# A change to a kernel

A Trainium2 kernel in raw Bass. Each change is traced through the code before it is run; then its result is given, and at the end why.

## The inputs

From the reference program:

~~~python
kernel_name = 'mk_gnn_preln_d1_gnn_r32_8099e9'
~~~

The reference program's inputs, by name, type and shape:

~~~text
x: float32 [50000, 128]
src: int32 [50000]
dst: int32 [50000]
edge_attr_128: float32 [50000, 128]
edge_type_8: int32 [50000]
L0_gnn_weight: float32 [2, 8, 128, 128]
L0_gnn_root: float32 [2, 128, 128]
L0_gnn_bias: float32 [2, 128]
L0_gnn_bn_gamma: float32 [2, 128]
L0_gnn_bn_beta: float32 [2, 128]
~~~

## The kernel

This version passes the check below. Parts that the changes do not touch are left out, as marked.

~~~python
import math
import concourse.bass as bass
from concourse import mybir
from contextlib import ExitStack
P = 128
FP32 = mybir.dt.float32
I32 = mybir.dt.int32
U32 = mybir.dt.uint32
BF16 = mybir.dt.bfloat16
ALU = mybir.AluOpType
ACT = mybir.ActivationFunctionType
BN_EPS = 1e-5
LN_EPS = 1e-5
def wait(eng, sem, value):
    if value > 0:
        eng.wait_ge(sem, value)
class Chain:
    def __init__(self, eng, sem):
        self.eng, self.sem, self.count = eng, sem, 0
# ... lines 20 to 24 left out
    def link(self, instruction):
        self.mark(instruction)
        self.join()
def gnn_kernel(nc, x, src, dst, edge_attr, edge_type, weight, root, bias, gamma, beta, out):
    N, D = x.shape
    E = src.shape[0]
    L, R = weight.shape[0], weight.shape[1]
    assert D == P and edge_attr.shape == (E, D) and L == 2
    CW = 8
    F = -(-N // (P * CW)) * CW
    FE = F
    NC = F // CW
    PV = N - (P - 1) * F
    CR = P * CW
# ... lines 39 to 45 left out
    T = P - 1
    H = 4
    W4 = H * D
    NT = -(-E // T)
    NTP = -(-NT // P) * P
    NB = NTP // P
    NG = -(-NT // H)
    FULLB = NT // P
    assert NB == FULLB + 1 and T * (P * FULLB) + T < E
# ... lines 55 to 66 stand in the diff
    KEPT = 38
# ... lines 68 to 79 stand in the diff
    assert 2 * (NE - 1) + 3 < NG - 1
    ARENA = KEPT * CW * D
    def tiles(g):
        return [s * NG + g for s in range(H) if s * NG + g < NT]
    ORDER = [(g, t) for g in range(NG) for t in tiles(g)]
    assert sorted(t for g, t in ORDER) == list(range(NT)) and tiles(0) == [s * NG for s in range(H)]
# ... lines 86 to 88 left out
    with ctx:
        def sb(name, shape, dt=FP32):
            return ctx.enter_context(nc.sbuf_tensor(name, shape, dt))
        def sem(name):
            return ctx.enter_context(nc.semaphore(name))
        def dram(name, shape):
            return nc.dram_tensor(name, shape, FP32, kind="Internal").ap()
        h1_tab = dram("h1_rows", [P * F, D])
        hn_tab = dram("hn_rows", [P * F, D])
        acc = [dram(f"acc_{l}", [P * F + NTP * P, D]) for l in range(L)]
# ... lines 99 to 115 left out
        def early(shape, dt=FP32):
            return part("arena", arena, shape, dt)
        def setup(shape, dt=FP32):
            return part("chunk", chunk_mem, shape, dt)
        ident = sb("ident", [P, P])
# ... lines 121 to 124 left out
        root_sb = sb("root_sb", [P, L * D])
        vec = sb("vec", [P, 6])
        bn_col = sb("bn_col", [P, L, 2])
        bn_b = sb("bn_b", [P, 2, D])
# ... lines 129 to 139 left out
        zeros = early([P, ZW])
# ... lines 141 to 164 left out
        through = sb("through", [P, 2])
# ... lines 166 to 168 left out
        MK = 3
# ... lines 170 to 192 left out
        MT = 4
        mt = early([P, MT, W4])
        rows_b = early([P, NB * P // 2])[:, :].bitcast(BF16).rearrange("p (b e) -> p b e", b=NB)
        iota_f = early([P, P])
        iota_i = setup([P, P], I32)
        ident_b = early([P, P // 2])[:, :].bitcast(BF16)
        mk = mk_mem.rearrange("p (s r n) -> p s r n", s=MK, r=R - 1)
        flags_from = used["arena"]
        sm = early([P, SM, W4])
# ... lines 202 to 208 stand in the diff
        is_type = arena[:, flags_from:flags_from + R * FE].rearrange("p (r e) -> p r e", r=R)
        both = [mk_mem[:, a * NB * (P + 1):a * NB * (P + 1) + FE] for a in range(3)]
        both += [mk_mem[:, 3 * NB * (P + 1) + NB * P + a * (NB * P + 4):][:, 0:FE] for a in range(R - 3)]
        st6 = sb("st6", [P, CW, 6])
        mv = sb("mv", [P, CW, 2])
        ve = sb("ve", [P, CW])
# ... lines 215 to 217 left out
        xc = chunk_mem[:, 0:SLOTS * CW * D].rearrange("p (s c d) -> p s c d", s=SLOTS, d=D)
        ac = chunk_mem[:, SLOTS * CW * D:2 * SLOTS * CW * D].rearrange("p (s c d) -> p s c d", s=SLOTS, d=D)
        ht = sb("ht", [P, 2, CW * D])
        spare = sb("spare", [P, 2, CW * D])
        eh = spare[:, :, :].rearrange("p a (b c d) -> p (a b) c d", b=2, d=D)
# ... lines 223 to 226 left out
        brs = sb("brs", [P, 1])
        mean_b = sb("mean_b", [P, 1])
# ... lines 229 to 250 stand in the diff
            return mem[:, s, :, :].rearrange("p c d -> p (c d)")
        def sums_at(c):
            k = c - KEPT
            if k < 0:
                return kept[:, c, :]
            if k < SPILLED + 2:
                return spare[:, k % 2, :]
            if c < NC - SLOTS:
                return flat_chunk(xc, place(1, c + 2))
            return flat_chunk(ac, c % SLOTS)
# ... lines 261 to 264 left out
        def x_last(c):
            s = c % SLOTS
            if s < 2:
                return xc[:, place(1, NC - 2 + s), :, :]
            return ht[:, s - 2, :].rearrange("p (c d) -> p c d", d=D)
        def pb(name):
            return ctx.enter_context(nc.psum_tensor(name, [P, W4], FP32))
        ps_t = [pb("ps_t0"), pb("ps_t1")]
        ps_y = [pb("ps_y0"), pb("ps_y1")]
# ... lines 274 to 279 stand in the diff
        consts = sem("consts")
        blank = sem("blank")
        src_in = sem("src_in")
        tm_in = sem("tm_in")
# ... lines 284 to 290 stand in the diff
        cols_ready = sem("cols_ready")
        cols_ps = sem("cols_ps")
# ... lines 293 to 307 left out
        cnt_got = sem("cnt_got")
        inv_ready = sem("inv_ready")
# ... lines 310 to 316 stand in the diff
        sd_ready = sem("sd_ready")
# ... lines 318 to 322 left out
        tr_ps = sem("tr_ps")
# ... lines 324 to 334 left out
        joined = sem("joined")
# ... lines 336 to 347 stand in the diff
        nve_ready = sem("nve_ready")
        nsd_ready = sem("nsd_ready")
        nrs_ready = sem("nrs_ready")
        nh_ready = sem("nh_ready")
        hT_ps = sem("hT_ps")
        hT_ready = sem("hT_ready")
        own_ps = sem("own_ps")
        sum_ready = sem("sum_ready")
        h1_out = [sem(f"h1_out{s}") for s in range(SLOTS)]
        sT_ps = sem("sT_ps")
        stat_read = sem("stat_read")
        keep_ready = sem("keep_ready")
# ... lines 360 to 363 left out
        bn_ready = sem("bn_ready")
        bnb_ps = sem("bnb_ps")
        bnb_ready = sem("bnb_ready")
# ... lines 367 to 374 left out
        def row_dma(eng, tile, a, c, semaphore, load):
            n = row_parts(c)[-1][1]
            far = bass.AP(a.tensor, c * CR * D, [[CW * D, n], [1, CW * D]]).rearrange("p (c d) -> p c d", d=D)
            for lo, hi in row_parts(c):
                o, i = (tile[lo:hi], far[lo:hi]) if load else (far[lo:hi], tile[lo:hi])
                eng.dma_start(o, i).then_inc(semaphore, 16)
        def table_dma(eng, tile, a, c, semaphore, load):
            far = bass.AP(a.tensor, c * CR * D, [[CW * D, P], [1, CW * D]])
            near = tile.rearrange("p c d -> p (c d)")
            o, i = (near, far) if load else (far, near)
            eng.dma_start(o, i).then_inc(semaphore, 16)
        def half_rows(k):
            return EARLY[k // 2] * CR + (k % 2) * H
        def rows_of(g):
            return len(tiles(g)) if early_half(g) is None else 2 * H
# ... lines 390 to 402 stand in the diff
            return gg % NG % RING[gg // NG]
        def got_count(gg):
            return 16 * sum(len(tiles(k % NG)) for k in range(gg + 1) if hb_slot(k) == hb_slot(gg))
        def tiles_done(gg, ring):
            return sum(len(tiles(k % NG)) for k in range(gg % ring, gg + 1, ring))
        def chunk_uses(c):
            return c // SLOTS + 1
# ... lines 410 to 420 left out
        def _(sp):
# ... lines 422 to 443 left out
            def edge_rows(g, l):
                gg = l * NG + g
                wait(sp, t_ready, gg - XB + 1)
                for lo, hi, j, w, e in xb_parts(g):
                    far = bass.AP(edge_attr.tensor, e * D, [[D, hi - lo], [T * NG * D, w], [1, D]])
                    sp.dma_start(xb[lo:hi, gg % XB, j:j + w, :], far).then_inc(xb_in[gg % XB], 16)
# ... lines 450 to 453 left out
            sp.dma_start(bass.AP(inv_tab.tensor, 1, [[F, P], [1, F]]), inv[:, :]).then_inc(inv_out, 16)
            sp.wait_ge(inv_out, 32)
            sp.dma_start(tm_inv[:, 0:FULLB, :], bass.AP(inv_tab.tensor, 0, [[T, P], [T * P, FULLB], [1, P]])).then_inc(tminv_in, 16)
            sp.dma_start(tm_inv[0:REST, FULLB, :], bass.AP(inv_tab.tensor, T * P * FULLB, [[T, REST], [1, P]])).then_inc(tminv_in, 16)
            def half_out(k):
# ... lines 459 to 530 stand in the diff
                    sp.wait_ge(spill_out[k % 2], 16 * len(range(k % 2, SPILLED, 2)))
                    sp.wait_ge(fT_ps, 2 * (k + 1))
                    sp.dma_start(kept[:, k, :], spill[:, k * CW * D:(k + 1) * CW * D]).then_inc(spill_in[k % 2], 16)
            for s in range(SLOTS):
                last = max(k for k in range(NC) if k % SLOTS == s)
                sp.wait_ge(f_out[s], 16 * sum(len(row_parts(k)) for k in range(s, NC, SLOTS)))
        @block.gpsimd
        def _(pool):
# ... lines 539 to 559 left out
            def scatter(g, t, l, add):
                gg = l * NG + g
                if t == g:
                    pool.wait_ge(ob_ready, gg + 1)
                if t // NG == 2 and g + 4 < NG:
                    pool.wait_ge(tr_ps, gg + 5)
                how = {"compute_op": ALU.add, "bounds_check": N - 1, "oob_is_err": False} if add else {}
                pool.indirect_dma_start(out=acc[l], out_offset=at(idx_t[:, t:t + 1]), in_=ob[:, gg % OB, t // NG, :],
                                        in_offset=None, **how).then_inc(scat_out[gg % OB], 16)
            def scatter_alone(g, t, l):
# ... lines 570 to 573 left out
                elif gg > 0:
                    pool.wait_ge(scat_out[(gg - 1) % OB], 16 * tiles_done(gg - 1, OB))
                scatter(g, t, l, True)
# ... lines 577 to 582 stand in the diff
                    pool.wait_ge(scat_out[s], 16 * tiles_done(last, OB))
                pool.wait_ge(join_at_ready, 1)
                pool.wait_ge(join_ready, l + 1)
                pool.indirect_dma_start(out=acc[l], out_offset=at(join_at[:, 0:1]), in_=join_sum[:, :], in_offset=None,
                                        bounds_check=N - 1, oob_is_err=False, compute_op=ALU.add).then_inc(joined, 16)
            pool.wait_ge(src_ready, 1)
            for g, t in ORDER[:gathers_before(0, 0)]:
                gather(g, t, 0)
# ... lines 591 to 597 stand in the diff
                            last = max(k for k in range(NC) if k % SLOTS == s)
# ... lines 599 to 605 stand in the diff
                        put(g, t, l)
                    join_streams(l)
            pool.wait_ge(flag_ready, 1)
            unsorted = pool.value_load(flag_i[0:1, 0:1], min_val=0, max_val=1)
            with pool.If(unsorted > 0):
                pool.wait_ge(cidx_ready, 1)
                pool.wait_ge(counts_zero, 16 * CZ)
                for j in range(FE):
                    wait(pool, counted, 16 * j)
                    pool.indirect_dma_start(out=key_count, out_offset=at(add_i[:, j:j + 1]), in_=in_tile[:, j:j + 1],
                                            in_offset=None, compute_op=ALU.add).then_inc(counted, 16)
                pool.wait_ge(counted, 16 * FE)
                for j in range(FE):
                    pool.indirect_dma_start(out=total[:, j:j + 1], out_offset=None, in_=key_count,
# ... lines 620 to 626 stand in the diff
            own = Chain(dve, dve_own)
# ... lines 628 to 634 left out
            v.memset(zeros[:, :], 0.0).then_inc(blank, 1)
# ... lines 636 to 782 left out
            def flat(ap):
                return ap.rearrange("p c d -> p (c d)")
# ... lines 785 to 832 left out
            def same_node(g, l):
# ... lines 834 to 837 left out
                for t in tiles(g):
                    c = slice(t // NG * D, (t // NG + 1) * D)
                    ins = v.tensor_scalar(sm[:, gg % SM, c], iota_f[:, :], ikey_t[:, t:t + 1], inv_t[:, t:t + 1],
                                          ALU.is_equal, ALU.mult)
                ins.then_inc(s_ready, 1)
# ... lines 843 to 851 left out
                dve.sem_inc(join_set, 1)
# ... lines 853 to 858 stand in the diff
                        join_plan()
# ... lines 860 to 873 left out
                def row_stats(c):
                    if c in HELD:
                        dve.wait_ge(held_in, 16 * sum(len(row_parts(k)) for k in HELD))
                    else:
                        dve.wait_ge(xc_in[place(0, c)], rows_count(0, c))
                    for j in range(CW):
                        own.mark(v.bn_stats(st6[:, j, :], rows_at(0, c)[:, j, :]))
                    own.join()
                    for j in range(CW):
                        own.mark(v.bn_aggr(mv[:, j, :], st6[:, j, :]))
                    own.join()
                    v.tensor_scalar(ve[:, :], mv[:, :, 1], LN_EPS, None, ALU.add).then_inc(nve_ready, 1)
                def row_scales(c):
                    u = late_chunks(c)
                    wait(dve, nh_ready, u - 1)
# ... lines 889 to 908 stand in the diff
                            dve.wait_ge(sT_ps, c + 1)
                            rows = ps_s[q][:, :]
                        else:
                            dve.wait_ge(keep_ready, 2 * c + q + 1)
# ... lines 913 to 927 stand in the diff
                v.tensor_scalar(bsd[:, :], bmv[:, 1:2], BN_EPS, None, ALU.add).then_inc(bn_var, 1)
                own.link(v.tensor_tensor(mean_b[:, :], bmv[:, 0:1], vec[:, 3 * l:3 * l + 1], ALU.add))
# ... lines 930 to 932 left out
                own.link(v.tensor_tensor(bn_col[:, l, 0:1], brs[:, :], vec[:, 3 * l + 1:3 * l + 2], ALU.mult))
                v.scalar_tensor_tensor(bn_col[:, l, 1:2], dev_b[:, :], bn_col[:, l, 0:1], vec[:, 3 * l + 2:3 * l + 3],
# ... lines 935 to 942 stand in the diff
                for q in range(2):
                    dve.wait_ge(fT_ps, 2 * c + q + 1)
                    rows = flat(x_last(c)[:, q * H:q * H + H, :])
                    v.tensor_tensor(rows, rows, ps_t[q][:, :], ALU.add).then_inc(f_ready, 1)
        @block.scalar
        def _(act):
            a_ = nc.scalar
            act.wait_ge(blank, 3)
            for l in range(L):
# ... lines 952 to 956 left out
                act.dma_start(root_sb[:, l * D:(l + 1) * D], root[l]).then_inc(params_in, 16)
            act.dma_start(bass.AP(inv_tab.tensor, 0, [[1, 1], [1, 1]]), zeros[0:1, 0:1]).then_inc(inv_out, 16)
            act.wait_ge(idx_in, 16 * 8)
# ... lines 960 to 966 stand in the diff
                b = min(n, a + ZW)
                act.dma_start(counts[:, a:b], zeros[:, 0:b - a]).then_inc(counts_zero, 16)
            def root_of(g):
                w = rows_of(g)
                act.wait_ge(ve_ready, g + 1)
                a_.activation(sd[:, 0:w], ve[:, 0:w], ACT.Sqrt).then_inc(sd_ready, 1)
            def normalised(g):
                act.wait_ge(rs_ready, g + 1)
                k = early_half(g)
                if k is not None:
                    for j in range(H):
                        row = eh[:, k % ES, j, :]
                        ins = a_.activation(row, row, ACT.Relu, scale=rstd[:, g % 2, H + j:H + j + 1],
                                            bias=nmr[:, g % 2, H + j:H + j + 1])
                    ins.then_inc(eh_ready, 1)
                for j in range(len(tiles(g))):
                    row = hb[:, hb_slot(g), j, :]
                    ins = a_.activation(row, row, ACT.Relu, scale=rstd[:, g % 2, j:j + 1], bias=nmr[:, g % 2, j:j + 1])
# ... lines 985 to 999 left out
            def carry(g, l):
# ... lines 1001 to 1004 left out
                if g == 0:
                    a_.activation(to, zeros[0:1, 0:w * D], ACT.Copy).then_inc(carried, 1)
                else:
                    act.wait_ge(o_ps, sums_done(l, g - 1))
                    a_.activation(to, ps_o[(gg - 1) % 2][0:1, 0:w * D], ACT.Copy).then_inc(carried, 1)
            def sums_out(g, l):
# ... lines 1011 to 1013 left out
                if gg >= OB:
# ... lines 1015 to 1029 stand in the diff
                        message(i + 1, l)
                    if l == 0 and i + 3 < NG:
# ... lines 1032 to 1035 left out
                        sums_out(i - 2, l)
                    if 0 <= i - 1 < NG:
# ... lines 1038 to 1061 stand in the diff
                    for j in range(CW):
                        row = rows_at(0, c)[:, j, :]
                        ins = a_.activation(row, row, ACT.Relu, scale=rstd[:, u % 2, j:j + 1], bias=nmr[:, u % 2, j:j + 1])
                    ins.then_inc(nh_ready, 1)
                def store_sums(c):
                    s = c % SLOTS
                    act.wait_ge(sum_ready, 2 * c + 2)
                    table_dma(act, ac[:, s, :, :], h1_tab, c, h1_out[s], False)
                def keep_sums(c):
                    for q in range(2):
                        act.wait_ge(sT_ps, NC + c + 1)
                        k = c - KEPT
# ... lines 1074 to 1101 stand in the diff
                    if spilled(c):
                        act.wait_ge(spill_in[(c - KEPT) % 2], 16 * ((c - KEPT) // 2 + 1))
                    sums = sums_last(c)
                    for q in range(2):
                        part_ = sums[:, q * W4:(q + 1) * W4]
                        a_.activation(part_, part_, ACT.Identity, scale=bn_col[:, 1, 0:1], bias=bn_col[:, 1, 1:2]).then_inc(aff_ready, 1)
# ... lines 1108 to 1112 left out
        def _(pe):
            te = nc.tensor
            def on_all(to, col):
                return te.matmul(to, col.to_broadcast([P, P]), ident[:, :], start=True, stop=True)
# ... lines 1117 to 1174 left out
            def products(g, j, l):
# ... lines 1176 to 1179 left out
                if j == 0:
                    pe.wait_ge(mk_ready, gg + 1)
                    wait(pe, yb_ready, gg - 1)
                for r in range(R - 1):
                    te.matmul(ps_y[gg % 2][:, c], mk[:, gg % MK, r, c], w_sb[l][:, r * D:(r + 1) * D], start=r == 0, stop=False)
                last = te.matmul(ps_y[gg % 2][:, c], mt[:, gg % MT, c], w_sb[l][:, (R - 1) * D:R * D], start=False, stop=True)
                if j == len(tiles(g)) - 1:
                    last.then_inc(y_ps, 1)
            def node_sums(g, l):
                gg = l * NG + g
                pe.wait_ge(s_ready, gg + 1)
                pe.wait_ge(carried, gg + 1)
                wait(pe, ob_ready, gg - 1)
# ... lines 1193 to 1222 stand in the diff
                            types(i + 2, l)
                            turn(i + 2, l)
                    if i >= 1:
                        node_sums(i - 1, l)
                    if l == 0 and i == 10:
                        pe.wait_ge(join_set, 1)
                        te.matmul(ps_t[1][0:J, 0:1], join_to[:, :], ones[0:1, 0:1], start=True, stop=True).then_inc(join_to_ps, 1)
                pe.wait_ge(ob_ready, (l + 1) * NG)
                for s in range(J):
# ... lines 1232 to 1285 stand in the diff
                    pe.wait_ge(aff_ready, 2 * c + q + 1)
                    wait(pe, f_ready, 2 * (c - 1) + q + 1)
                    for j in range(H):
                        a = (q * H + j) * D
                        last = te.transpose(ps_t[q][:, j * D:(j + 1) * D], sums[:, a:a + D], ident[:, :])
                    last.then_inc(fT_ps, 1)
# ... lines 1292 to 1308 left out
~~~

## The check

Each version is built for the chip and then run in the instruction-level simulator with its race detector on. The run must end, and the outputs must be finite and agree with the reference within bounds. A version can fail by a data race, a semaphore race, a deadlock, NaN or inf, wrong values, a read of memory that it has not written, or a refusal by the build. The simulator fills memory that was never written with NaN and refuses most reads of bytes that still belong to an earlier tile.

## Change 1, to the kernel above

~~~diff
--- before.py
+++ after.py
@@ -55,12 +55,12 @@
     REST = NT - FULLB * P
     ENDW = E - (T * (NT - 1) - 1)
     HB, XB, SM, OB = 20, 4, 3, 4
-    LEAD, LAST_LEAD = (20, 9), 7
+    LEAD, LAST_LEAD = (20, 24), 7
     SLOTS = 4
     AHEAD = 2
-    RING = (HB, 9)
+    RING = (HB, HB + 4)
+    IN = SLOTS + 2
     HELD = [6 * i + 6 for i in range(8)]
-    OWN_FIRST = [3 * i + 2 for i in range(9)]
     ZW = 14 * D
     ZN = F * D // ZW
     CZ = -(-((KEYS + P) // P) // ZW)
@@ -68,12 +68,7 @@
     EARLY = [c for c in range(NC) if c % 2 == 1]
     NE = 2 * len(EARLY)
     ES = 4
-    ROWS = [[c for c in range(NC) if c not in (HELD, OWN_FIRST)[l]] for l in range(2)]
-    NR = [len(ROWS[l]) for l in range(2)]
-    def own_half(g):
-        k = (g - 6) // 4
-        return k if g >= 6 and (g - 6) % 4 == 0 and k < 2 * len(OWN_FIRST) else None
-    assert 6 + 4 * 2 * len(OWN_FIRST) <= NG
+    ROWS = [c for c in range(NC) if c not in HELD]
     def early_half(g):
         k = g // 2 - 1
         return k if g % 2 == 1 and 0 <= k < NE else None
@@ -202,7 +197,7 @@
         yb = early([P, 2, H, D])
         ob = early([P, OB, H, D])
         hb_from = used["arena"]
-        hb = early([P, HB, H, D])
+        hb = early([P, RING[1], H, D])
         assert flags_from + R * FE <= used["arena"]
         tm_inv = ob[:, OB - 1, :, :]
         assert flags_from + R * FE <= used["arena"] - NB * P and NB == H
@@ -229,22 +224,20 @@
         dev_b = sb("dev_b", [P, 1])
         kept = arena[:, 0:KEPT * CW * D].rearrange("p (k n) -> p k n", k=KEPT)
         assert used["arena"] <= ARENA and used["chunk"] <= 2 * SLOTS * CW * D, used
-        OWN_PLACES = 7
-        assert hb_from + RING[1] * W4 <= (KEPT - OWN_PLACES) * CW * D and len(OWN_FIRST) <= OWN_PLACES + 2
-        def own_at(i):
-            if i < OWN_PLACES:
-                return kept[:, KEPT - OWN_PLACES + i, :]
-            return spare[:, i - OWN_PLACES, :]
-        assert all(c < KEPT - OWN_PLACES + i for i, c in enumerate(OWN_FIRST[:OWN_PLACES])) and all(c < KEPT for c in OWN_FIRST)
         HELD_SLOTS = [k for k in range(NG - HB, NG) if k % HB % 2 == 0 and k % HB + 1 < HB][:len(HELD)]
         assert len(HELD_SLOTS) == len(HELD)
         def place(l, c):
-            return ROWS[l].index(c) % SLOTS
+            return ROWS.index(c) % SLOTS if l == 0 else c % SLOTS
         def rows_at(l, c):
             if l == 0 and c in HELD:
                 k = HELD_SLOTS[HELD.index(c)] % HB
                 return hb[:, k:k + 2, :, :].rearrange("p s c d -> p (s c) d")
             return xc[:, place(l, c), :, :]
+        def acc_at(l, c):
+            if l == 0:
+                return ac[:, c % SLOTS, :, :]
+            s = c % IN
+            return ac[:, s, :, :] if s < SLOTS else ht[:, s - SLOTS, :].rearrange("p (c d) -> p c d", d=D)
         SPILLED = NC - KEPT - 2 - 2 - SLOTS
         assert SPILLED > 0 and SPILLED + 2 <= KEPT
         def flat_chunk(mem, s):
@@ -274,6 +267,12 @@
         ps_o = [pb("ps_o0"), pb("ps_o1")]
         ps_s = [pb("ps_s0"), pb("ps_s1")]
         ps_turn, ps_type = ps_t[0], ps_s
+        def turn_banks(l, c):
+            return (ps_t, ps_s)[l * (c % 2)]
+        def own_banks(l, c):
+            return (ps_o, ps_y)[l * (c % 2)]
+        def sum_banks(l, c):
+            return (ps_s, ps_o, ps_y)[l * (c % 3)]
         pool_own = sem("pool_own")
         dve_own = sem("dve_own")
         dve_slow = sem("dve_slow")
@@ -284,7 +283,7 @@
         idx_in = sem("idx_in")
         params_in = sem("params_in")
         counts_zero = sem("counts_zero")
-        acc_zero = [sem("acc_zero0"), sem("acc_zero1")]
+        acc_zero = sem("acc_zero")
         flag_ps = sem("flag_ps")
         falls_ready = sem("falls_ready")
         flag_ready = sem("flag_ready")
@@ -310,7 +309,7 @@
         inv_out = sem("inv_out")
         tminv_in = sem("tminv_in")
         inv_ps = sem("inv_ps")
-        got = [sem(f"got{s}") for s in range(HB)]
+        got = [sem(f"got{s}") for s in range(max(RING))]
         xb_in = [sem(f"xb_in{s}") for s in range(XB)]
         scat_out = [sem(f"scat_out{s}") for s in range(OB)]
         ve_ready = sem("ve_ready")
@@ -336,12 +335,10 @@
         ob_ready = sem("ob_ready")
         xc_in = [sem(f"xc_in{s}") for s in range(SLOTS)]
         held_in = sem("held_in")
-        own_in = [sem("own_in0"), sem("own_in1")]
-        ownT_ps = sem("ownT_ps")
-        ownT_ready = sem("ownT_ready")
-        first_ps = sem("first_ps")
-        first_ready = sem("first_ready")
         ac_in = [sem(f"ac_in{s}") for s in range(SLOTS)]
+        own_ready = sem("own_ready")
+        own_out = [sem(f"own_out{s}") for s in range(SLOTS)]
+        sum_in = [sem(f"sum_in{s}") for s in range(IN)]
         eh_in = [sem(f"eh_in{s}") for s in range(ES)]
         eh_out = [sem(f"eh_out{s}") for s in range(ES)]
         eh_ready = sem("eh_ready")
@@ -390,13 +387,11 @@
         def late_chunks(c):
             return sum(1 for k in range(c) if k not in EARLY)
         def rows_count(l, c):
-            before = ROWS[0] if l == 1 else ROWS[0][:ROWS[0].index(c) + 1]
+            before = ROWS if l == 1 else ROWS[:ROWS.index(c) + 1]
             n = sum(16 if k in EARLY else 16 * len(row_parts(k)) for k in before if place(0, k) == place(l, c))
-            return n if l == 0 else n + 16 * (ROWS[1].index(c) // SLOTS + 1)
+            return n if l == 0 else n + 16 * (c // SLOTS + 1)
         def turned_count(l, c):
-            if l == 0:
-                return c + 1
-            return NC + sum(1 for k in ROWS[1] if k <= c)
+            return l * NC + c + 1
         def slot_uses(gg, ring):
             return gg // ring + 1
         def hb_slot(gg):
@@ -459,72 +454,66 @@
                 sp.wait_ge(eh_ready, k + 1)
                 sp.dma_start(bass.AP(hn_tab.tensor, half_rows(k) * D, [[CW * D, P], [1, H * D]]),
                              eh[:, k % ES, :, :].rearrange("p c d -> p (c d)")).then_inc(eh_out[k % ES], 16)
-            for l in range(L):
-                for n in range(NG):
-                    if l > 0 or n >= 2:
-                        edge_rows(n, l)
-                    k = early_half(n + 2)
-                    if l == 0 and k is not None:
-                        wait(sp, eh_out[k % ES], 16 * (k // ES))
-                        sp.dma_start(eh[:, k % ES, :, :], bass.AP(x.tensor, half_rows(k) * D, [[CW * D, P], [1, H * D]])
-                                     .rearrange("p (c d) -> p c d", d=D)).then_inc(eh_in[k % ES], 16)
-                    k = early_half(n - 4)
-                    if l == 0 and k is not None:
-                        half_out(k)
-                    if l == 0 and n % 3 == 0 and n // 3 < ZN:
-                        far = bass.AP(acc[1].tensor, (n // 3) * ZW, [[F * D, P], [1, ZW]])
-                        sp.dma_start(far, zeros[:, :]).then_inc(acc_zero[1], 16)
-                    for i, c in enumerate(HELD):
-                        if l == 0 and n == min(HELD_SLOTS[i] + 5, NG - 1):
-                            sp.wait_ge(tr_ps, HELD_SLOTS[i] + 2)
-                            row_dma(sp, rows_at(0, c), x, c, held_in, True)
-                    if l == 1 and n % 8 == 6 and n // 8 < len(OWN_FIRST):
-                        i = n // 8
-                        if i == 0:
-                            for s in range(SLOTS):
-                                last = max(k for k in range(NC) if k % SLOTS == s)
-                                sp.wait_ge(h1_out[s], 16 * chunk_uses(last))
-                        else:
-                            sp.wait_ge(ownT_ps, 2 * (i - 1))
-                        table_dma(sp, own_at(i).rearrange("p (c d) -> p c d", d=D), h1_tab, OWN_FIRST[i], own_in[i % 2], True)
-                def node_rows(k):
-                    c = ROWS[l][k]
-                    s = place(l, c)
-                    if k >= SLOTS:
-                        sp.wait_ge(hT_ps, turned_count(l, ROWS[l][k - SLOTS]))
-                    elif l == 1:
-                        sp.wait_ge(hT_ps, NC)
-                    if l == 0 and c not in EARLY:
-                        row_dma(sp, xc[:, s, :, :], x, c, xc_in[s], True)
-                    else:
-                        table_dma(sp, xc[:, s, :, :], (hn_tab, h1_tab)[l], c, xc_in[s], True)
-                if l == 0:
-                    for g in range(NG - 4, NG):
-                        if early_half(g) is not None:
-                            half_out(early_half(g))
-                    for s in range(ES):
-                        sp.wait_ge(eh_out[s], 16 * len(range(s, NE, ES)))
-                if l > 0:
-                    for s in range(SLOTS):
-                        last = max(k for k in range(NC) if k % SLOTS == s)
-                        sp.wait_ge(h1_out[s], 16 * chunk_uses(last))
-                for k in range(SLOTS):
-                    node_rows(k)
-                sp.wait_ge(joined, 16 * (l + 1))
-                for c in range(NC):
-                    s = c % SLOTS
-                    if c + AHEAD < NC and c + AHEAD in ROWS[l][SLOTS:]:
-                        node_rows(ROWS[l].index(c + AHEAD))
-                    wait(sp, sT_ps, l * NC + c - SLOTS + 1)
-                    if l == 0:
-                        wait(sp, h1_out[s], 16 * (c // SLOTS))
-                    table_dma(sp, ac[:, s, :, :], acc[l], c, ac_in[s], True)
-            sp.wait_ge(hT_ps, turned_count(1, NC - 1))
+            for n in range(NG):
+                if n >= 2:
+                    edge_rows(n, 0)
+                k = early_half(n + 2)
+                if k is not None:
+                    wait(sp, eh_out[k % ES], 16 * (k // ES))
+                    sp.dma_start(eh[:, k % ES, :, :], bass.AP(x.tensor, half_rows(k) * D, [[CW * D, P], [1, H * D]])
+                                 .rearrange("p (c d) -> p c d", d=D)).then_inc(eh_in[k % ES], 16)
+                k = early_half(n - 4)
+                if k is not None:
+                    half_out(k)
+                for i, c in enumerate(HELD):
+                    if n == min(HELD_SLOTS[i] + 5, NG - 1):
+                        sp.wait_ge(tr_ps, HELD_SLOTS[i] + 2)
+                        row_dma(sp, rows_at(0, c), x, c, held_in, True)
+            def node_rows(k):
+                c = ROWS[k]
+                s = place(0, c)
+                if k >= SLOTS:
+                    sp.wait_ge(hT_ps, turned_count(0, ROWS[k - SLOTS]))
+                if c not in EARLY:
+                    row_dma(sp, xc[:, s, :, :], x, c, xc_in[s], True)
+                else:
+                    table_dma(sp, xc[:, s, :, :], hn_tab, c, xc_in[s], True)
+            for g in range(NG - 4, NG):
+                if early_half(g) is not None:
+                    half_out(early_half(g))
+            for s in range(ES):
+                sp.wait_ge(eh_out[s], 16 * len(range(s, NE, ES)))
+            for k in range(SLOTS):
+                node_rows(k)
+            sp.wait_ge(joined, 16)
+            for c in range(NC):
+                s = c % SLOTS
+                if c + AHEAD < NC and c + AHEAD in ROWS[SLOTS:]:
+                    node_rows(ROWS.index(c + AHEAD))
+                wait(sp, sT_ps, c - SLOTS + 1)
+                wait(sp, h1_out[s], 16 * (c // SLOTS))
+                table_dma(sp, ac[:, s, :, :], acc[0], c, ac_in[s], True)
+            sp.wait_ge(hT_ps, NC)
+            for c in range(NC):
+                s = c % SLOTS
+                if c >= SLOTS:
+                    sp.wait_ge(hT_ps, turned_count(1, c - SLOTS))
+                sp.wait_ge(h1_out[s], 16 * (chunk_uses(c) if c < SLOTS else chunk_uses(NC - 1 - (NC - 1 - s) % SLOTS)))
+                table_dma(sp, xc[:, s, :, :], h1_tab, c, xc_in[s], True)
+                if c == SLOTS:
+                    for n in range(XB):
+                        edge_rows(n, 1)
+            for n in range(XB, NG):
+                edge_rows(n, 1)
+            sp.wait_ge(joined, 16 * 2)
+            for c in range(NC):
+                wait(sp, sT_ps, NC + c - IN + 1 if c >= IN else 0)
+                table_dma(sp, acc_at(1, c), acc[1], c, sum_in[c % IN], True)
             for c in range(NC):
                 s = c % SLOTS
                 wait(sp, f_out[s], 16 * (c // SLOTS))
-                if c == 2:
-                    sp.wait_ge(own_ps, 2 * turned_count(1, NC - 1))
+                if c in (2, 3):
+                    sp.wait_ge(sT_ps, NC + max(k for k in range(NC) if k % IN == SLOTS + c - 2) + 1)
                 row_dma(sp, x_last(c), x, c, x_in[s], True)
                 k = c - SLOTS
                 if 0 <= k < SPILLED:
@@ -577,6 +566,7 @@
             def gathers_before(n, l):
                 first, least = LEAD[l] * H, LAST_LEAD * H
                 return min(NT, first + n * (NT - first) // (NT - least))
+            assert all(LEAD[l] <= RING[l] for l in range(L))
             def join_streams(l):
                 for s in range(OB):
                     last = max(k for k in range((l + 1) * NG) if k % OB == s)
@@ -591,7 +581,7 @@
             def layers(put):
                 for l in range(L):
                     if l == 0:
-                        pool.wait_ge(acc_zero[0], 16 * ZN)
+                        pool.wait_ge(acc_zero, 16 * ZN)
                         pool.wait_ge(idx_ready, 1)
                     else:
                         for s in range(SLOTS):
@@ -599,7 +589,8 @@
                             pool.wait_ge(h1_out[s], 16 * chunk_uses(last))
                         for g, t in ORDER[:gathers_before(0, l)]:
                             gather(g, t, l)
-                        pool.wait_ge(acc_zero[1], 16 * ZN)
+                        for s in range(SLOTS):
+                            pool.wait_ge(own_out[s], 16 * len(range(s, NC, SLOTS)))
                     for n, (g, t) in enumerate(ORDER):
                         for k in range(gathers_before(max(n - 1, 0), l), gathers_before(n, l)):
                             gather(*ORDER[k], l)
@@ -620,7 +611,7 @@
                                             in_offset=at(key_i[:, j:j + 1])).then_inc(cnt_got, 16)
                 layers(scatter_alone)
             with pool.Else():
-                layers(lambda g, t, l: scatter(g, t, l, False))
+                layers(lambda g, t, l: scatter(g, t, l, l == 1))
         @block.vector
         def _(dve):
             v = nc.vector
@@ -853,6 +844,13 @@
             def join_rows():
                 dve.wait_ge(join_to_ps, 1)
                 v.tensor_copy(join_at[:, :], ps_t[1][0:J, 0:1]).then_inc(join_at_ready, 1)
+            def own_rows_out(c):
+                s = c % SLOTS
+                dve.wait_ge(h1_out[s], 16 * len(range(s, NC, SLOTS)))
+                wait(dve, own_out[s], 16 * (c // SLOTS))
+                for q in range(2):
+                    dve.wait_ge(own_ps, 2 * (NC + c) + q + 1)
+                    v.tensor_copy(flat(ac[:, s, q * H:q * H + H, :]), own_banks(1, c)[q][:, :]).then_inc(own_ready, 1)
             for l in range(L):
                 for i in range(-3, NG):
                     if l == 0 and i == 8:
@@ -889,20 +887,14 @@
                     dve.wait_ge(nsd_ready, u + 1)
                     own.link(v.reciprocal(rstd[:, u % 2, :], sd[:, :]))
                     v.scalar_tensor_tensor(nmr[:, u % 2, :], mv[:, :, 0], -1.0, rstd[:, u % 2, :], ALU.mult, ALU.mult).then_inc(nrs_ready, 1)
-                def add_own(c, l=l):
+                def add_own(c):
                     s = c % SLOTS
-                    cc = l * NC + c
-                    dve.wait_ge(ac_in[s], 16 * (l * chunk_uses(NC - 1 - (NC - 1 - s) % SLOTS) + chunk_uses(c)))
+                    dve.wait_ge(ac_in[s], 16 * chunk_uses(c))
                     for q in range(2):
                         rows = flat(ac[:, s, q * H:q * H + H, :])
-                        if l == 1 and c in OWN_FIRST:
-                            i = OWN_FIRST.index(c)
-                            dve.wait_ge(first_ready, 2 * i + q + 1)
-                            v.tensor_tensor(rows, rows, own_at(i)[:, q * W4:(q + 1) * W4], ALU.add).then_inc(sum_ready, 1)
-                        else:
-                            dve.wait_ge(own_ps, 2 * (turned_count(l, c) - 1) + q + 1)
-                            v.tensor_tensor(rows, rows, ps_o[q][:, :], ALU.add).then_inc(sum_ready, 1)
-                def features(c):
+                        dve.wait_ge(own_ps, 2 * c + q + 1)
+                        v.tensor_tensor(rows, rows, ps_o[q][:, :], ALU.add).then_inc(sum_ready, 1)
+                def features(c, l=l):
                     n = row_parts(c)[-1][1]
                     for q in range(2):
                         if l == 0:
@@ -913,15 +905,19 @@
                             rows = sums_at(c)[:, q * W4:(q + 1) * W4]
                         ins = v.bn_stats(bstat[:, 2 * c + q, :], rows.rearrange("p (w d) -> p w d", d=D)[:, :, 0:n])
                         ins.then_inc(stat_read, 1)
-                for c in range(NC + 4):
-                    if l == 0 and c < NC and c not in EARLY:
-                        row_stats(c)
-                    if 0 <= c - 2 < NC:
-                        add_own(c - 2)
-                    if l == 0 and c < NC and c not in EARLY:
-                        row_scales(c)
-                    if c >= 4:
-                        features(c - 4)
+                if l == 0:
+                    for c in range(NC + 4):
+                        if c < NC and c not in EARLY:
+                            row_stats(c)
+                        if 0 <= c - 2 < NC:
+                            add_own(c - 2)
+                        if c < NC and c not in EARLY:
+                            row_scales(c)
+                        if c >= 4:
+                            features(c - 4)
+                else:
+                    for c in range(NC):
+                        features(c)
                 dve.wait_ge(params_in, 16 * 5 * L)
                 dve.wait_ge(stat_read, 2 * NC * (l + 1))
                 own.link(v.bn_aggr(bmv[:, :], bstat[:, :, :].rearrange("p n k -> p (n k)")))
@@ -935,8 +931,10 @@
                                        ALU.mult, ALU.add).then_inc(bn_ready, 1)
                 if l == 0:
                     dve.wait_ge(bnb_ps, 1)
-                    own.link(v.tensor_copy(bn_b[:, :, :].rearrange("p k d -> p (k d)"), ps_o[0][:, 0:2 * D]))
+                    own.link(v.tensor_copy(bn_b[:, :, :].rearrange("p k d -> p (k d)"), ps_y[1][:, 0:2 * D]))
                     dve.sem_inc(bnb_ready, 1)
+                    for c in range(NC):
+                        own_rows_out(c)
             for c in range(NC):
                 s = c % SLOTS
                 dve.wait_ge(x_in[s], 16 * sum(len(row_parts(k)) for k in range(s, c + 1, SLOTS)))
@@ -960,7 +958,7 @@
             act.wait_ge(src_in, 16 * 6)
             act.wait_ge(tm_in, 16 * 12)
             for a in range(ZN):
-                act.dma_start(bass.AP(acc[0].tensor, a * ZW, [[F * D, P], [1, ZW]]), zeros[:, :]).then_inc(acc_zero[0], 16)
+                act.dma_start(bass.AP(acc[0].tensor, a * P * ZW, [[ZW, P], [1, ZW]]), zeros[:, :]).then_inc(acc_zero, 16)
             n = (KEYS + P) // P
             counts = key_count.rearrange("(p c) u -> p (c u)", p=P)
             for a in range(0, n, ZW):
@@ -1015,15 +1013,21 @@
                     act.wait_ge(scat_out[gg % OB], 16 * tiles_done(gg - OB, OB))
                 a_.activation(ob[:, gg % OB, 0:w, :].rearrange("p w d -> p (w d)"), ps_o[gg % 2][:, 0:w * D],
                               ACT.Copy).then_inc(ob_ready, 1)
-            def first_turned(k):
-                act.wait_ge(ownT_ps, k + 1)
-                if k >= 2:
-                    act.wait_ge(first_ps, k - 1)
-                a_.activation(ht[:, k % 2, 0:W4], ps_t[1][:, :], ACT.Relu, scale=bn_col[:, 0, 0:1],
-                              bias=bn_col[:, 0, 1:2]).then_inc(ownT_ready, 1)
-            def first_out(k):
-                act.wait_ge(first_ps, k + 1)
-                a_.activation(own_at(k // 2)[:, k % 2 * W4:(k % 2 + 1) * W4], ps_t[1][:, :], ACT.Copy).then_inc(first_ready, 1)
+            def own_rows(c, l):
+                u = turned_count(l, c) - 1
+                for q in range(2):
+                    act.wait_ge(hT_ps, u + 1)
+                    wait(act, own_ps, 2 * (u - 2) + q + 1)
+                    part_ = ht[:, u % 2, q * W4:(q + 1) * W4]
+                    if l == 0:
+                        ins = a_.activation(part_, ps_t[q][:, :], ACT.Copy)
+                    else:
+                        ins = a_.activation(part_, turn_banks(1, c)[q][:, :], ACT.Relu, scale=bn_col[:, 0, 0:1], bias=bn_col[:, 0, 1:2])
+                    ins.then_inc(hT_ready, 1)
+            def store_own(c):
+                s = c % SLOTS
+                act.wait_ge(own_ready, 2 * c + 2)
+                table_dma(act, ac[:, s, :, :], acc[1], c, own_out[s], False)
             for l in range(L):
                 for i in range(-3, NG + 2):
                     if 0 <= i + 1 < NG:
@@ -1038,24 +1042,9 @@
                         carry(i - 1, l)
                     if l == 0 and i + 3 < NG:
                         normalised(i + 3)
-                    if l == 1 and i >= 1 and own_half(i - 1) is not None:
-                        first_turned(own_half(i - 1))
-                    if l == 1 and i >= 3 and own_half(i - 3) is not None:
-                        first_out(own_half(i - 3))
                 act.wait_ge(join_ps, l + 1)
                 wait(act, joined, 16 * l)
                 a_.activation(join_sum[:, :], ps_y[0][0:J, 0:D], ACT.Copy).then_inc(join_ready, 1)
-                def own_rows(c, l=l):
-                    u = turned_count(l, c) - 1
-                    for q in range(2):
-                        act.wait_ge(hT_ps, u + 1)
-                        wait(act, own_ps, 2 * (u - 2) + q + 1)
-                        part_ = ht[:, u % 2, q * W4:(q + 1) * W4]
-                        if l == 0:
-                            ins = a_.activation(part_, ps_t[q][:, :], ACT.Copy)
-                        else:
-                            ins = a_.activation(part_, ps_t[q][:, :], ACT.Relu, scale=bn_col[:, 0, 0:1], bias=bn_col[:, 0, 1:2])
-                        ins.then_inc(hT_ready, 1)
                 def rows_scaled(c):
                     u = late_chunks(c)
                     act.wait_ge(nrs_ready, u + 1)
@@ -1074,28 +1063,33 @@
                         if 2 <= k < SPILLED + 2:
                             act.wait_ge(spill_out[k % 2], 16 * (k // 2))
                             act.wait_ge(stat_read, 2 * NC + 2 * (c - 2) + q + 1)
-                        a_.activation(sums_at(c)[:, q * W4:(q + 1) * W4], ps_s[q][:, :], ACT.Copy).then_inc(keep_ready, 1)
+                        a_.activation(sums_at(c)[:, q * W4:(q + 1) * W4], sum_banks(1, c)[q][:, :], ACT.Copy).then_inc(keep_ready, 1)
                     if spilled(c):
                         act.wait_ge(keep_ready, 2 * c + 2)
                         act.dma_start(spill[:, k * CW * D:(k + 1) * CW * D], sums_at(c)).then_inc(spill_out[k % 2], 16)
-                for c in range(NC + 3):
-                    if l == 0:
+                if l == 0:
+                    for c in range(NC + 3):
                         if c < NC and c not in EARLY:
                             act.wait_ge(nve_ready, late_chunks(c) + 1)
                             a_.activation(sd[:, :], ve[:, :], ACT.Sqrt).then_inc(nsd_ready, 1)
                         if 0 <= c - 1 < NC:
-                            own_rows(c - 1)
+                            own_rows(c - 1, 0)
                         if 0 <= c - 2 < NC:
                             store_sums(c - 2)
                         if c < NC and c not in EARLY:
                             rows_scaled(c)
-                    else:
-                        if c < NC and c not in OWN_FIRST:
-                            own_rows(c)
-                        if c >= 3:
-                            keep_sums(c - 3)
+                else:
+                    for c in range(NC):
+                        keep_sums(c)
                 act.wait_ge(bn_var, l + 1)
                 a_.activation(bsq[:, :], bsd[:, :], ACT.Sqrt).then_inc(bn_sd, 1)
+                if l == 0:
+                    act.wait_ge(bn_ready, 1)
+                    for c in range(NC + 2):
+                        if c < NC:
+                            own_rows(c, 1)
+                        if c >= 2:
+                            store_own(c - 2)
             act.wait_ge(bn_ready, 2)
             for c in range(NC + 1):
                 if c < NC:
@@ -1193,30 +1187,44 @@
                 for j in range(len(tiles(g))):
                     c = slice(j * D, (j + 1) * D)
                     te.matmul(ps_o[gg % 2][:, c], sm[:, gg % SM, c], yb[:, gg % 2, j, :], start=True, stop=True).then_inc(o_ps, 1)
-            def first_rows(k):
-                i = k // 2
-                pe.wait_ge(own_in[i % 2], 16 * (i // 2 + 1))
-                wait(pe, first_ready, k)
-                for j in range(H):
-                    a = (k % 2 * H + j) * D
-                    last = te.transpose(ps_t[1][:, j * D:(j + 1) * D], own_at(i)[:, a:a + D], ident[:, :])
-                last.then_inc(ownT_ps, 1)
-            def first_product(k):
-                pe.wait_ge(ownT_ready, k + 1)
-                for j in range(H):
-                    last = te.matmul(ps_t[1][:, j * D:(j + 1) * D], ht[:, k % 2, j * D:(j + 1) * D], root_sb[:, D:2 * D],
-                                     start=True, stop=True)
-                last.then_inc(first_ps, 1)
+            def rows_turned(c, l):
+                if l == 0 and c not in EARLY:
+                    pe.wait_ge(nh_ready, late_chunks(c) + 1)
+                else:
+                    pe.wait_ge(xc_in[place(l, c)], rows_count(l, c))
+                wait(pe, hT_ready, 2 * (turned_count(l, c) - 1 - l))
+                for j in range(CW):
+                    last = te.transpose(turn_banks(l, c)[j // H][:, (j % H) * D:(j % H + 1) * D], rows_at(l, c)[:, j, :], ident[:, :])
+                last.then_inc(hT_ps, 1)
+            def own_product(c, l):
+                u = turned_count(l, c) - 1
+                for q in range(2):
+                    pe.wait_ge(hT_ready, 2 * u + q + 1)
+                    if l == 0:
+                        wait(pe, sum_ready, 2 * (c - 1) + q + 1)
+                    else:
+                        wait(pe, own_ready, 2 * (c - 2) + q + 1)
+                    for j in range(H):
+                        k = (q * H + j) * D
+                        last = te.matmul(own_banks(l, c)[q][:, j * D:(j + 1) * D], ht[:, u % 2, k:k + D], root_sb[:, l * D:(l + 1) * D],
+                                         start=True, stop=True)
+                    last.then_inc(own_ps, 1)
+            def sums_turned(c, l):
+                if l == 0:
+                    pe.wait_ge(sum_ready, 2 * c + 2)
+                    wait(pe, stat_read, 2 * c)
+                else:
+                    pe.wait_ge(sum_in[c % IN], 16 * (c // IN + 1))
+                    wait(pe, keep_ready, 2 * (c - 2))
+                for j in range(CW):
+                    last = te.transpose(sum_banks(l, c)[j // H][:, (j % H) * D:(j % H + 1) * D], acc_at(l, c)[:, j, :], ident[:, :])
+                last.then_inc(sT_ps, 1)
             for l in range(L):
                 for i in range(-2, NG + 1):
                     if l == 0 and i == 0:
                         pe.wait_ge(tminv_in, 32)
                         cols(ps_t[1], tm_inv).then_inc(inv_ps, 1)
                     for j in range(H):
-                        if l == 1 and j == 2 and own_half(i) is not None:
-                            first_rows(own_half(i))
-                        if l == 1 and j == 2 and i >= 2 and own_half(i - 2) is not None:
-                            first_product(own_half(i - 2))
                         if 0 <= i < NG:
                             products(i, j, l)
                         if j == 1 and 0 <= i + 2 < NG:
@@ -1232,54 +1240,29 @@
                     last = te.matmul(ps_y[0][0:J, 0:D], join_mix[:, s, :], ob[0:1, (l * NG + NG - 1) % OB, s, :],
                                      start=s == 0, stop=s == J - 1)
                 last.then_inc(join_ps, 1)
-                def rows_turned(c, l=l):
-                    if l == 0 and c not in EARLY:
-                        pe.wait_ge(nh_ready, late_chunks(c) + 1)
-                    else:
-                        pe.wait_ge(xc_in[place(l, c)], rows_count(l, c))
-                    wait(pe, hT_ready, 2 * (turned_count(l, c) - 1))
-                    for j in range(CW):
-                        last = te.transpose(ps_t[j // H][:, (j % H) * D:(j % H + 1) * D], rows_at(l, c)[:, j, :], ident[:, :])
-                    last.then_inc(hT_ps, 1)
-                def own_product(c, l=l):
-                    u = turned_count(l, c) - 1
-                    for q in range(2):
-                        pe.wait_ge(hT_ready, 2 * u + q + 1)
-                        before = [k for k in ROWS[1] if k < c] if l == 1 else list(range(c))
-                        if before or l == 1:
-                            pe.wait_ge(sum_ready, 2 * (l * NC + (before[-1] if before else -1)) + q + 1)
-                        for j in range(H):
-                            k = (q * H + j) * D
-                            last = te.matmul(ps_o[q][:, j * D:(j + 1) * D], ht[:, u % 2, k:k + D], root_sb[:, l * D:(l + 1) * D],
-                                             start=True, stop=True)
-                        last.then_inc(own_ps, 1)
-                def sums_turned(c, l=l):
-                    cc = l * NC + c
-                    s = c % SLOTS
-                    pe.wait_ge(sum_ready, 2 * cc + 2)
-                    if l == 0:
-                        wait(pe, stat_read, 2 * c)
-                    else:
-                        pe.wait_ge(stat_read, 2 * NC)
-                        wait(pe, keep_ready, 2 * c)
-                    for j in range(CW):
-                        last = te.transpose(ps_s[j // H][:, (j % H) * D:(j % H + 1) * D], ac[:, s, j, :], ident[:, :])
-                    last.then_inc(sT_ps, 1)
-                for c in range(NC + 3):
-                    if l == 1 and c < NC and c not in OWN_FIRST:
-                        rows_turned(c)
-                    if 0 <= c - 1 < NC and (l == 0 or c - 1 not in OWN_FIRST):
-                        own_product(c - 1)
-                    if c >= 3:
-                        sums_turned(c - 3)
-                    if l == 0 and c < NC:
-                        rows_turned(c)
                 if l == 0:
+                    for c in range(NC + 3):
+                        if 0 <= c - 1 < NC:
+                            own_product(c - 1, 0)
+                        if c >= 3:
+                            sums_turned(c - 3, 0)
+                        if c < NC:
+                            rows_turned(c, 0)
                     pe.wait_ge(bn_ready, 1)
                     for k in range(2):
-                        last = on_all(ps_o[0][:, k * D:(k + 1) * D], bn_col[:, 0, k:k + 1])
+                        last = on_all(ps_y[1][:, k * D:(k + 1) * D], bn_col[:, 0, k:k + 1])
                     last.then_inc(bnb_ps, 1)
-                    pe.wait_ge(bnb_ready, 1)
+                    for c in range(NC + 1):
+                        if c < NC:
+                            rows_turned(c, 1)
+                        if c == 2:
+                            pe.wait_ge(bnb_ready, 1)
+                        if c >= 1:
+                            own_product(c - 1, 1)
+                    pe.wait_ge(own_ready, 2 * NC)
+                else:
+                    for c in range(NC):
+                        sums_turned(c, 1)
             for c in range(NC):
                 sums = sums_last(c)
                 for q in range(2):
~~~

### Trace

1. The diff, in order.
- Constants: `LEAD` (20, 24), `RING` (20, 24), `IN = 6`; `OWN_FIRST` goes; `ROWS` covers layer 0 only.
- `hb` takes 24 slots in the arena; `own_at` goes; `place(1, c)` is `c % 4`; `acc_at` adds `ht` as places 4 and 5.
- Bank pickers `turn_banks`, `own_banks` and `sum_banks`.
- Semaphores: `acc_zero` single, `own_ready`, `own_out`, `sum_in`, four more `got`.
- SP: layer 0 alone, then h1 rows into `xc`, edges, `acc[1]` loads.
- Pool waits on `own_out`; layer 1 scatters add.
- DVE: `own_rows_out`; layer 1 only runs `features`. The bn broadcast moves to `ps_y[1]`.
- ACT: `own_rows(c, 1)` and `store_own` after layer 0; `keep_sums` alone in layer 1.
- PE: layer 1 turning and own products before layer 1's edges; `sums_turned(c, 1)` after.

2. Sizes. `NB == H` gives NT between 385 and 512, and `HELD` ends at 48, so NC is at least 49. N near 50000 fits: F = 392, NC = 49, ZN = 28, SPILLED = 3. These serve as trial numbers.

3. Does the larger `hb` fit? It grows by 4*512 floats = 8 KiB inside the fixed arena of 38*1024 = 38912 floats. Several `early` parts are left out, so no total can be formed. The visible ones are zeros 1792, mt 2048, rows_b 256, iota 128, ident_b 64, sm 1536, yb 1024, ob 2048 and hb 12288, 21184 in all, leaving 17728 for `xb`, `mk` and others. Nothing printed shows an overflow. Semaphores: eight names go and sixteen come, net eight.

4. Zeroing `acc[0]`: piece a starts at `a * P * ZW` with rows of ZW, so 28 pieces tile P*F*D exactly. For `acc[1]`, `store_own` writes every chunk, all 128 partitions of CW rows: 49*1024 rows = P*F. The trash rows beyond stay unwritten. Does anything touch them? Layer 1 scatters now carry `bounds_check: N - 1`, so trash indices at or above N are dropped. SP reads only the P*F rows.

5. Do adds double count in the sorted branch? Layer 0 uses unordered plain writes for the same indices, so a valid row can have only one writer among the scatters per layer. One add onto the own product gives the same total. The Trainium skill's DMA page warns that accumulates overlapping on the same bytes lose data; the rows here are distinct, and `join_streams` waits on all `scat_out` before its add. Pool waits on all `own_out` before the first layer 1 scatter.

6. SP, h1 loads. `hT_ps` >= NC frees `xc`. For c = 0..3 it waits `h1_out[s]` >= 16, already passed during the layer 0 loads, whose reuse waits keep the stores of a slot one at a time. c = 4 waits for all 13 stores of slot 0. Counts: `rows_count(1, c)` adds all layer 0 increments of that place plus 16*(c//4+1), matching one DMA per use. c >= 4 waits `turned_count(1, c-4)`. Edge loads 0..3 after c = 4 need `t_ready` at most NG, a layer 0 value. No block there.

7. PE banks in the own phase. c = 0 turns into `ps_t`, waiting `hT_ready` >= 2*(NC-1). Is chunk NC-1 of layer 0 still being read there? `own_product(NC-1, 0)` already waited for 2*NC on PE. c = 1 uses `ps_s`, last read by `features`, behind `bn_ready`. c = 2 waits 2*(NC+1), exactly chunk 0. Own products: c = 0 into `ps_o`, free after `bn_ready`; c = 1 into `ps_y`, whose bank 1 holds the broadcast, but that product follows the `bnb_ready` wait at trip 2. c = 2 waits `own_ready` 1 then 2. The final trip writes chunk 48 and then PE waits `own_ready` 2*NC before reusing banks.

8. ACT and DVE in that phase. `ht[u % 2]` is rewritten after `own_ps` of u-2. DVE copies into `ac[s]` after every `h1_out[s]` store and after the layer 0 `sT_ps` waits in `features`; c >= 4 waits the store of c-4. Cycle check at trip 6: ACT `own_rows(6)` needs product 4, which needs copy 2, which has a free slot; `store_own(4)` comes later on ACT and copy 8 needs it only then. `store_own(47)` and `store_own(48)` come at trips 49 and 50. The PSUM page's bank rule is kept: each q is a separate bank.

9. Gathers. 96 initial tiles fill groups 0..23, each in its own slot of 24. At n = 2 tile 96 enters group 24, whose reuse needs group 0 turned, independent of the scatters. The scatter at group g waits `tr_ps` for g+4. With NT = 394, tiles gathered by n = 4g are about 96 + 3.26g, against 4g+20 needed: at g = 94, 402 capped to 394 against 396 capped to 394. Enough. `got_count` uses the same `hb_slot`, so slots 20..23 start at zero correctly. The body of `gather` is left out.

10. Final sums. Loads wait `joined` 32, which follows every `own_out`, hence the last reads of `ht` and `xc`. Place reuse at c = 6 waits NC+1. `sums_turned` at c = 2 writes `ps_y[0]`, last read by ACT into `join_sum`; `wait(pe, keep_ready, 0)` does nothing. The race closes through `sum_in[2]`, issued after `joined`, which follows `join_ready`. c = 3 waits `keep_ready` 2, chunk 0, same banks. Good.

11. Overlays. `keep_sums(43)` and `(44)` write `xc` 1 and 2; x loads use places 3 and 0. `keep_sums(45..48)` write `ac` 1, 2, 3, 0, whose last loads are chunks 43, 44, 45, 48, all turned by the matching `sT_ps`. Arena writes follow `joined`, so `hb` and `xb` are idle. The x loads into `ht` wait for chunks 46 (place 4) and 47 (place 5), the right last ones. Spare chunks keep their `stat_read` and `spill_out` waits, and `features` follows on DVE with no wait back on itself.

12. Weighing. No certain fault appears. The riskiest new access is PE's write of `ps_y[0]` at c = 2 with a void `keep_ready` wait, closed by `pe.wait_ge(sum_in[c % IN], ...)` behind `sp.wait_ge(joined, 16 * 2)`. Next comes the accumulate onto `acc[1]`, closed by Pool's `own_out` wait. The remaining doubt is arena space and the unprinted `gather`. The forecast is a pass.

Verdict before the run: it passes the check (chance of passing: 80 in 100).

### Result

The version passed the check. It also gave the right result on a Trainium2 chip.

## Why change 1 passed

A near version failed with a data race:

~~~text
PsumBankConflict: PSUM bank conflict (core 0): Activation READ(ps_s0) and the earlier DVE READ(ps_s0) both use PSUM bank 6, partitions 0-31, and nothing orders them: the earlier instruction is DVE instruction #4950 and engine Activation is only synchronized with DVE instructions through #4949.
Prior Instruction I-28290 : DVE BNStats wait:S[sT_ps]>=50 out=[dt.float32@bstat_set:[[588, 128], [1, 6]]] in=[dt.float32@ps_s0_set:[[512, 128], [1, 512]]]  update:S[stat_read]++1
[cut]
~~~

From that version to this one:

~~~diff
--- before.py
+++ after.py
@@ -898,6 +898,10 @@
                     n = row_parts(c)[-1][1]
                     for q in range(2):
-                        dve.wait_ge(sT_ps, l * NC + c + 1)
-                        rows = sum_banks(l, c)[q][:, :]
+                        if l == 0:
+                            dve.wait_ge(sT_ps, c + 1)
+                            rows = ps_s[q][:, :]
+                        else:
+                            dve.wait_ge(keep_ready, 2 * c + q + 1)
+                            rows = sums_at(c)[:, q * W4:(q + 1) * W4]
                         ins = v.bn_stats(bstat[:, 2 * c + q, :], rows.rearrange("p (w d) -> p w d", d=D)[:, :, 0:n])
                         ins.then_inc(stat_read, 1)
@@ -1059,4 +1063,5 @@
                         if 2 <= k < SPILLED + 2:
                             act.wait_ge(spill_out[k % 2], 16 * (k // 2))
+                            act.wait_ge(stat_read, 2 * NC + 2 * (c - 2) + q + 1)
                         a_.activation(sums_at(c)[:, q * W4:(q + 1) * W4], sum_banks(1, c)[q][:, :], ACT.Copy).then_inc(keep_ready, 1)
                     if spilled(c):
@@ -1211,5 +1216,4 @@
                 else:
                     pe.wait_ge(sum_in[c % IN], 16 * (c // IN + 1))
-                    pe.wait_ge(stat_read, 2 * (NC + max(c - 2, 0)))
                     wait(pe, keep_ready, 2 * (c - 2))
                 for j in range(CW):
~~~

The easiest place to break is layer 1's final sums, where ACT's `keep_sums` and DVE's `features` both need the chunk that PE turned. The near version's DVE read `sum_banks(l, c)[q]` behind `sT_ps` only. Its message shows `BNStats` with `wait:S[sT_ps]>=50`, which is 49 + 0 + 1: layer 1, chunk 0, reading `ps_s0`. ACT's copy reads the same bank behind the same semaphore, so the two reads have no order. The message states the rule, and the Trainium skill's PSUM page agrees: different engines on one bank and quadrant collide, even read against read.

Here ACT alone reads PSUM. DVE waits `keep_ready, 2 * c + q + 1` and reads the SBUF copy, `sums_at(c)`. PE may then drop its `stat_read` wait: the banks rotate by three, and `wait(pe, keep_ready, 2 * (c - 2))` covers both halves of chunk c - 3. The SBUF read creates one new reuse hazard in `spare`, closed by `act.wait_ge(stat_read, 2 * NC + 2 * (c - 2) + q + 1)`: chunk 40 waits for the statistics of chunk 38.

The first bank uses also hold: `sum_in` behind `joined` follows the `join_sum` read of `ps_y[0]`.

The trace in hindsight. Steps 7, 10 and 11 carried the forecast: bank use before and after the edge phase, and the final overlays. The gap is that steps 10 and 11 never state that DVE's statistics read SBUF after `keep_ready`, so that ACT and DVE do not share a bank. Step 11 touches it only with "Spare chunks keep their stat_read and spill_out waits", and step 12 ranks `ps_y[0]` as riskiest instead. The message's 50 confirms the trial NC of 49. Steps 3 and 9 rested on left-out arena parts and the unprinted body of `gather`; the pass settles the arena space and the gather order for this input in the simulator.

To carry over. When a change rotates PSUM banks between phases, list every engine that reads each bank, reads against reads included. When one reader moves to an SBUF copy, check the wait on that copy and the wait before its buffer is reused.
